# A change to a kernel

A Trainium2 kernel in raw Bass. Each change is traced through the code before it is run; then its result is given, and at the end why.

## The inputs

From the reference program:

~~~python
kernel_name = 'mk_cond_resid_d4_seqx_r4_1e3813'
~~~

The reference program's inputs, by name, type and shape:

~~~text
x: float32 [16, 256, 256]
cond_1024: float32 [16, 256]
L0_cond_Wx: float32 [256, 256]
L0_cond_Wh: float32 [256, 256]
L0_cond_b: float32 [256]
L1_cond_Wx: float32 [256, 1024]
L1_cond_Wh: float32 [256, 1024]
L1_cond_b: float32 [1024]
L2_cond_gate_w: float32 [768, 4]
L2_cond_gate_b: float32 [4]
L2_cond_time_w: float32 [256, 8]
L2_cond_time_b: float32 [8]
L2_cond_ew1: float32 [4, 256, 1024]
L2_cond_eb1: float32 [4, 1024]
L2_cond_ew2: float32 [4, 1024, 256]
L2_cond_eb2: float32 [4, 256]
L2_cond_sw1: float32 [256, 1024]
L2_cond_sb1: float32 [1024]
L2_cond_sw2: float32 [1024, 256]
L2_cond_sb2: float32 [256]
L3_cond_base_up: float32 [256, 256]
L3_cond_base_down: float32 [256, 256]
L3_cond_ln_gamma: float32 [256]
L3_cond_ln_beta: float32 [256]
L3_cond_W1: float32 [256, 256]
L3_cond_bias1: float32 [256]
L3_cond_W2: float32 [256, 8192]
L3_cond_bias2: float32 [8192]
~~~

## The kernel

This version passes the check below. Parts that the changes do not touch are left out, as marked.

~~~python
from contextlib import ExitStack
import concourse.bass as bass
import numpy as np
from concourse import mybir
F32 = mybir.dt.float32
F16 = mybir.dt.float16
I32 = mybir.dt.int32
ALU = mybir.AluOpType
ACT = mybir.ActivationFunctionType
AX_X = mybir.AxisListType.X
P = 128
B, T, D = 16, 256, 256
# ... lines 13 to 19 stand in the diff
SHARED = E
F = 1024
M = F // P
R = 8
K3 = 3 * R
Q = 4
HI, LO = 0, 1
# ... lines 27 to 33 left out
SEGMENTS = [(0, HEAD), (HEAD, WRIST), (WRIST, T)]
IG_TILES = [0, 1, 6, 7]
F_TILES = [2, 3]
O_TILES = [4, 5]
NIG = len(IG_TILES)
TURNS = T // H
F_SLOTS, O_SLOTS = 4, 2
def build_program(nc, a, out, scratch):
    ctx = ExitStack()
    with ctx:
        def sb(name, shape, dt):
            return ctx.enter_context(nc.sbuf_tensor(name, shape, dt))
        def sem(name):
            return ctx.enter_context(nc.semaphore(name))
        X = sb("X", [P, C, B, T], F32)
        XHL = sb("XHL", [P, 2, C, B, T], F16)
        WE = sb("WE", [P, 2 * (E + 1), 2, C * F], F16)
# ... lines 51 to 61 left out
        AW1 = before_sw2[:, 2 * C * D:3 * C * D].rearrange("p (c n) -> p c n", c=C)
# ... lines 63 to 67 left out
        idf = sb("idf", [P, P], F32)
        id64 = sb("id64", [P, P], F16)
        XR = seq[:, 10240:11264].rearrange("p (h c t b) -> p h c t b", h=2, c=C, t=U)
# ... lines 71 to 80 left out
        ig = sb("ig", [P, C * B], F32)
# ... lines 82 to 103 left out
        condT = sb("condT", [P, C, B], F32)
# ... lines 105 to 108 left out
        cond = sb("cond", [B, D], F32)
        sq, ln = gel[0:B, 0, :], gel[0:B, 1, :]
# ... lines 111 to 113 left out
        lnT = sb("lnT", [P, C, B], F32)
# ... lines 115 to 119 left out
        bank = [ctx.enter_context(nc.psum_tensor(f"bank{i}", [P, 512], F32)) for i in range(8)]
# ... lines 121 to 127 stand in the diff
            n = int(np.prod(shape))
# ... lines 129 to 134 left out
        before = late(E, E, B)
# ... lines 136 to 139 left out
        tmp_bm, b1sel = late(2, B, M), late(2, B, M)
# ... lines 141 to 148 stand in the diff
        low = [stage[1][0:K3, 512 * i:512 * (i + 1)].bitcast(F16) for i in range(4)]
        adead = WE[:].rearrange("p j h n -> p (j h n)")
# ... lines 151 to 159 left out
        early_f = dead[:, 3 * C * D:4 * C * D].rearrange("p (c n) -> p c n", c=C)
        EARLY = ((0, 0), (0, 1), (1, 0))
        EARLY_PAIR = B // 2 - 2
# ... lines 163 to 171 stand in the diff
            pe_h a_g v_gh v_gl pe_d v_y
# ... lines 173 to 177 left out
        PIECE = 256
        N_RNN, N_LSTM, N_MATRIX = 1, 16, 8
# ... lines 180 to 185 left out
        def lstm_piece(i):
            w, c, gate = i // 8, i // 4 % 2, i % 4
            scale = (S_LSTM, S_LSTM / 2)[w] * (2 if gate == 3 else 1)
            at = slice(gate * D, (gate + 1) * D)
            return (stage[w][:, (i % 8) * PIECE:(i % 8 + 1) * PIECE], scale, LW[:, HI, w, c, at], LW[:, LO, w, c, at])
# ... lines 191 to 194 left out
        def expert_piece(j, i):
            at = slice(i * PIECE, (i + 1) * PIECE)
            part_ = lambda h: WE[:, bass.ds(j, 1), h, at].rearrange("p o n -> p (o n)")
            return stage[0][:, at], S_W1, part_(HI), part_(LO)
        PIECES = 2 * E * N_MATRIX
        def low_block(it):
            return 1 <= it <= 2 * E
        def expert_window(it, u):
# ... lines 203 to 206 left out
                return None
# ... lines 208 to 215 stand in the diff
            return b * 4 + (16 - 4 * r)
        cols = lambda name, k: a[name].rearrange("(m p) -> p m", p=P)
        def small_tables(engine):
# ... lines 219 to 227 left out
            for dst, src in small:
                engine.dma_start(dst, src).then_inc(s["ld_small"], 16)
        def adapter_steps(engine, step):
            first, turns = 3, 2
# ... lines 232 to 239 left out
        def _(sp):
            with nc.allow_non_contiguous_dma(reason="small tables, once"):
                sp.dma_start(cond[:, :], a["cond_1024"]).then_inc(s["ld_cond"], 16)
                wide = lambda w: w.rearrange("(c p) n -> p c n", p=P)
                def load_x(half, quarter):
# ... lines 245 to 252 stand in the diff
                for row in (0, 32):
                    sp.dma_start(bias_rows[row:row + 1, 0:4 * D],
                                 a["L1_cond_b"].rearrange("(a n) -> a n", a=1)).then_inc(s["ld_bias"], 16)
                    sp.dma_start(bias_rows[row:row + 1, 4 * D:5 * D],
                                 a["L0_cond_b"].rearrange("(a n) -> a n", a=1)).then_inc(s["ld_bias"], 16)
# ... lines 258 to 265 stand in the diff
                small_tables(sp)
                sp.wait_ge(s["v_wlo"], N_RNN + N_LSTM // 2)
                sp.dma_start(stage[0][:, :].rearrange("p (c n) -> p c n", c=C), wide(a["L2_cond_sw1"])
                             ).then_inc(s["ld_stage0"], 16)
                sp.wait_ge(s["v_wlo"], LSTM_SPLIT)
                sp.dma_start(stage[1][:, :].rearrange("p (m n) -> p m n", m=M), wide(a["L2_cond_sw2"])
                             ).then_inc(s["ld_stage1"], 16)
                def load_piece(i):
                    j, k = divmod(i, N_MATRIX)
                    sp.wait_ge(s["v_wlo"], SHARED_SPLIT + i + 1 - N_MATRIX if j else LSTM_SPLIT + k + 1)
                    src = a[("L2_cond_ew1", "L2_cond_ew2")[j % 2]][j // 2]
                    at = slice(k * PIECE, (k + 1) * PIECE)
                    if j % 2 == 0:
                        c, cols_ = divmod(k * PIECE, F)
                        src = src[c * P:(c + 1) * P, cols_:cols_ + PIECE]
                    else:
                        src = src[k * P:(k + 1) * P, :]
                    sp.dma_start(stage[0][:, at], src).then_inc(s[f"ld_e{k}"], 16)
                def load_low_part(j, k):
                    if k == 0:
                        if j == 0:
                            sp.wait_ge(s["v_wlo"], SHARED_SPLIT)
                        else:
                            sp.wait_ge(s["pe_w2"], j)
# ... lines 290 to 317 left out
                for g in range(Q * C):
                    for place, h in enumerate((HI, LO, HI) if g // C in LEFT else (HI, HI, LO)):
                        for t in range(4):
                            at = g % C * P + t * LOW_D
                            dst = scratch[place, :, g // C, at:at + LOW_D].rearrange("(b r) d -> b r d", r=R)
# ... lines 323 to 327 left out
            def store_out(b, slot):
                sp.wait_ge(s["a_out"], b * 2 + 2)
                sp.dma_start(out[bass.ds(b, 1), :, :].rearrange("o (k p) d -> p (o k) d", p=P),
                             y4[:, slot]).then_inc(s[f"st_out{slot}"], 16)
            def step(b, r, prev, this, next1, next2):
                if not isinstance(b, int) or b + 4 < B:
                    sp.wait_ge(s["pe_e1"], b + 1)
# ... lines 335 to 340 left out
            for slot in range(2):
                sp.wait_ge(s[f"st_out{slot}"], 16 * (B // 2))
        @block.gpsimd
        def _(pool):
            nc.gpsimd.memset(idf[:], 0.0).then_inc(s["g_const"], 1)
            nc.gpsimd.memset(id64[:], 0.0).then_inc(s["g_const"], 1)
            nc.gpsimd.memset(bias_rows[:], 0.0).then_inc(s["g_const"], 1)
            pool.wait_ge(s["g_const"], 3)
            for ident, one in ((idf, 1.0), (id64, S_AD)):
# ... lines 350 to 371 stand in the diff
                pool.wait_ge(s["p_x1"], H * k + H)
                for c in range(C):
                    x = X[:, c, :, k * H:(k + 1) * H].rearrange("p b t -> p t b")
                    if part_ == HI:
                        nc.gpsimd.tensor_copy(xs[:, HI, c, at, :], x).then_inc(s["p_x1h"], 1)
                    else:
                        pool.wait_ge(s["p_x1h"], C * k + c + 1)
                        nc.gpsimd.tensor_tensor(xs[:, LO, c, at, :], x, xs[:, HI, c, at, :], ALU.subtract
                                                ).then_inc(s["p_x1l"], 1)
            pool.wait_ge(s["a_xr"], 1)
            nc.gpsimd.tensor_tensor(XR[:, LO, 0], X[:, 0, :, 0:U].rearrange("p b t -> p t b"),
# ... lines 383 to 401 stand in the diff
            for e in range(E):
                hot = oh[:, :, e].rearrange("p k (b o) -> p k b o", o=1).to_broadcast([P, 2, B, M])
# ... lines 404 to 424 left out
            pool.wait_ge(s["v_y"], 2 * NB + 2)
# ... lines 426 to 433 left out
            def x3_lo(b, slot):
                pool.wait_ge(s["a_x3"], b + 1)
                x = X[:, :, bass.ds(b, 1), :].rearrange("p c o t -> p c (o t)")
                TT(X3[:, slot, LO], x, X3[:, slot, HI], ALU.subtract).then_inc(s["p_x3"], 1)
# ... lines 438 to 440 left out
        @block.scalar
# ... lines 442 to 447 stand in the diff
                                 (AW1[:, :, :], a["L3_cond_W1"].rearrange("(c p) n -> p c n", p=P))):
                    act.dma_start(dst, src).then_inc(s["ld_first"], 16)
            act.wait_ge(s["v_ln"], 1)
            nc.scalar.activation(st[:, 1:2], st[:, 3:4], ACT.Sqrt).then_inc(s["a_ln"], 1)
# ... lines 452 to 464 stand in the diff
            weight_hi(rnn_piece())
            for m in range(C):
# ... lines 467 to 487 stand in the diff
                nc.scalar.activation(RH[:, r % 2, HI], z, ACT.Tanh, scale=1 / S_RNN).then_inc(s["a_rh"], 1)
# ... lines 489 to 504 left out
            def seed(place_, tiles, done):
                n = tiles.stop - tiles.start
                act.wait_ge(s["p_gate_bias"], 5)
                nc.scalar.activation(place_.rearrange("p (m t) -> p m t", t=H * B),
                                     gate_bias[:, tiles].rearrange("p (m o) -> p m o", o=1).to_broadcast(
# ... lines 510 to 516 stand in the diff
# ... lines 517 to 522 left out
            def seed_ig(n):
                turn = n // H
                if n % H == H - 1 and turn < TURNS - 2:
                    act.wait_ge(s["a_tc"], n + 1)
# ... lines 527 to 532 stand in the diff
# ... lines 533 to 544 left out
            def shared_hi(tile, m):
                act.wait_ge(s["pe_d"], tile - 3)
# ... lines 547 to 557 stand in the diff
                    piece += 1
            def block_steps(it, first, last, matrix=False):
                for u in range(U):
                    lstm_gates(it, u)
                    if not first and u > 0:
                        for m in done_tiles(it, u - 1):
# ... lines 564 to 583 stand in the diff
                        if i == 0:
                            act.wait_ge(s["v_const"], 6)
# ... lines 586 to 658 left out
        def _(dve):
# ... lines 660 to 670 left out
            def weight_lo(n, piece):
# ... lines 672 to 681 stand in the diff
            V.memset(c2[:], 0.0).then_inc(s["v_const"], 1)
# ... lines 683 to 688 left out
            V.tensor_scalar(st[:, 3:4], st[:, 2:3], 1.0 / D, 1e-5, ALU.mult, ALU.add).then_inc(s["v_ln"], 1)
# ... lines 690 to 696 stand in the diff
            link(V.tensor_scalar(cond2[:], flat, 2.0, None, ALU.mult))
            link(V.tensor_copy(lasth(RH, HI), flat))
# ... lines 699 to 713 stand in the diff
                link(V.tensor_scalar(bias_hi[:, lo:hi_], bias_rows[:, lo:hi_], scale, None, ALU.mult))
                link(V.tensor_copy(bias_pad[0:1, lo:hi_], bias_hi[0:1, lo:hi_]))
# ... lines 716 to 738 left out
            def x_lo(blk, c):
                dve.wait_ge(s["a_xr"], 2 * blk + c)
                V.tensor_tensor(XR[:, LO, c], X[:, c, :, blk * U:(blk + 1) * U].rearrange("p b t -> p t b"),
                                XR[:, HI, c], ALU.subtract).then_inc(s["v_xl"], 1)
# ... lines 743 to 746 left out
            def split_g(tile, m):
# ... lines 748 to 750 left out
                dve.wait_ge(s["v_gh"], tile + 1 - (NB + 1) * M)
# ... lines 752 to 759 stand in the diff
            def lstm_step(blk, u, rnn=True):
                n = blk * U + u
                slot = u % 2
                hh = LH[:, slot, HI].rearrange("p c b -> p (c b)")
                hl = LH[:, slot, LO].rearrange("p c b -> p (c b)")
                ti, tg = [tig[:, 2 * k:2 * k + 2, :].rearrange("p c b -> p (c b)") for k in range(2)]
                x = X[:, :, :, bass.ds(blk * U + u, 1)].rearrange("p c b o -> p (c b o)")
                dve.wait_ge(s["a_ig"], n + 1)
                if n:
                    dve.wait_ge(s["v_c2"], n)
                V.scalar_tensor_tensor(ig[:], ti, 1.0, tg, ALU.add, ALU.mult)
                dve.wait_ge(s["a_f"], n + 1)
                V.scalar_tensor_tensor(fc[:], tf[:], 1.0, c2[:], ALU.add, ALU.mult).then_inc(s["v_fc"], 1)
                dve.wait_ge(s["pe_o"], n + 1)
                o_slot = n // H % O_SLOTS * 2 * C * H * B
                V.reduce_sum(oz[:], OB[:, o_slot:o_slot + 2 * C * H * B].rearrange(
                    "p (a m t b) -> p m t b a", a=2, m=C, t=H)[:, :, u % H], AX_X).then_inc(s["v_oz"], 1)
# ... lines 777 to 783 stand in the diff
                    dve.wait_ge(s["v_x2"], n)
                V.scalar_tensor_tensor(h2[:], to[:], 1.0, tc[:], ALU.add, ALU.mult).then_inc(s["v_h2"], 1)
# ... lines 786 to 798 stand in the diff
            weight_lo(0, rnn_piece())
# ... lines 800 to 813 stand in the diff
            def cut_sums(h, ks):
                if h == HI:
                    dve.wait_ge(s["v_x2p"], 2 * (U // H) * (NB - 1))
                for k in ks:
                    lo, hi_ = spans[k]
                    free(V.reduce_sum(part[:, h, k, :], xhl[:, h, :, lo:hi_], AX_X))
            def seg_sums():
                dve.wait_ge(s["v_sum"], 2 * (NB - 1))
# ... lines 822 to 832 left out
            def means2():
# ... lines 834 to 837 left out
            def silu_cond():
# ... lines 839 to 841 left out
            def last_weights():
# ... lines 843 to 846 left out
            def modulation():
# ... lines 848 to 853 left out
# ... lines 854 to 860 stand in the diff
                V.tensor_tensor(low_f[:], low_bank, low_bias[:], ALU.add).then_inc(s["v_low"], 1)
            def low_lo(g, k):
                dve.wait_ge(s["a_low"], g + 1)
                r = slice(k * R // 2, (k + 1) * R // 2)
                part_ = lambda h: rows[:, h, bass.ds(g, 1)].rearrange("p o r d -> p (o r) d")[:, r]
                V.scalar_tensor_tensor(part_(LO), low_f[:].rearrange("p (d r) -> p r d", r=R)[:, r], S_LOW, part_(HI),
# ... lines 867 to 878 stand in the diff
# ... lines 879 to 1066 left out
        def _(pe):
            MM = nc.tensor.matmul
# ... lines 1069 to 1073 left out
            pe.sem_inc(s["pe_d"], M)
# ... lines 1075 to 1122 stand in the diff
                    z = RB[:, m * G * B:(m + 1) * G * B]
                    MM(z, bias_pad[:, 4 * D + m * P:4 * D + (m + 1) * P], ones_pad[:, 0:G * B],
                       start=(m == 0), stop=False, skip_group_check=True)
                    for c in range(C):
# ... lines 1127 to 1134 stand in the diff
                    rnn_x(blk, r // G)
                if n > 0:
                    pe.wait_ge(s["a_rh"], n)
                for m in range(C):
# ... lines 1139 to 1150 stand in the diff
                                      start=False, stop=(c == C - 1), skip_group_check=True)
                    last.then_inc(s["pe_r"], 1)
                    return
                for m in range(C):
                    for c in range(C):
                        last = MM(z[:, :, m, r % G], RW[:, HI, 1, c, m * P:(m + 1) * P], RH[:, old, :, c],
                                  start=False, stop=(c == C - 1), skip_group_check=True)
                last.then_inc(s["pe_r"], 1)
            def lstm_step(blk, u):
# ... lines 1160 to 1178 left out
                for i, tile in enumerate(IG_TILES):
                    for c in range(C):
# ... lines 1181 to 1187 stand in the diff
                        MM(z_f[:, i], w(HI, c, tile), LH[:, old, HI, c], start=False, stop=False, skip_group_check=True)
                        MM(z_f[:, i], w(LO, c, tile), LH[:, old, HI, c], start=False, stop=False, skip_group_check=True)
# ... lines 1190 to 1218 left out
            def shared_hidden(blk, m, halves=range(C)):
                tile = blk * M + (M + m)
# ... lines 1221 to 1226 stand in the diff
                hidden(tile, lambda h, c: SW1[:, h, c, m * P:(m + 1) * P],
                       lambda h, c: XHL[:, h, c, :, bass.ds(blk * U, U)], HB[m % 2], free, halves)
            def shared_down(blk, m, halves=range(C)):
                if m == 0 and 0 in halves:
                    pe.wait_ge(s["v_y"], 2 * blk + 2)
                    if blk == 0:
                        pe.wait_ge(s["v_wlo"], SHARED_SPLIT)
# ... lines 1234 to 1253 left out
            def ig_x(turn, i):
                pe.wait_ge(s["p_x1l"], C * (turn + 1))
                if turn >= 2:
                    pe.wait_ge(s["a_ig_seed"], turn - 1)
                lstm_x(IG[turn % 2][:, i * H * B:(i + 1) * H * B], IG_TILES[i], turn, turn < 2, i == 0)
            def f_x(turn, i, n):
                pe.wait_ge(s["p_x1l"], C * (turn + 1))
                if turn >= F_SLOTS:
                    pe.wait_ge(s["a_f_seed"], turn - 3)
                if turn:
                    pe.wait_ge(s["a_f"], n + 1)
                at = (turn % F_SLOTS * C + i) * H * B
                lstm_x(FB[:, at:at + H * B], F_TILES[i], turn, turn < F_SLOTS, turn == i == 0)
# ... lines 1267 to 1284 left out
            pe.wait_ge(s["v_wlo"], N_RNN)
            pe.wait_ge(s["v_const"], 5)
# ... lines 1287 to 1308 stand in the diff
                for k in range(2):
# ... lines 1310 to 1320 left out
            def last_logits():
                pe.wait_ge(s["v_sum"], 2 * NB)
# ... lines 1323 to 1326 left out
            def spread_logits():
                pe.wait_ge(s["v_gate"], 2)
                MM(RB[:, P:P + E * B], ones_e[:, :], lg_diag[:].rearrange("p e b -> p (e b)"), start=True, stop=True,
                   skip_group_check=True).then_inc(s["pe_gate"], 1)
# ... lines 1331 to 1341 stand in the diff
                            if kind == "h":
                                shared_hidden(it - 1, m, halves)
# ... lines 1344 to 1349 stand in the diff
                            low_rank(it - 1, LOW_WINDOWS.index(u), (it - 1) * M + (M + done))
# ... lines 1351 to 1366 left out
            pe.wait_ge(s["a_g"], (NB + 1) * M)
# ... lines 1368 to 1422 left out
            def step(b, r, prev, this, next1, next2):
# ... lines 1424 to 1441 left out
                if prev:
# ... lines 1443 to 1452 left out
                    for tt in range(2):
                        for l in range(C):
                            last = three(bank[2 + tt][:, 0:256], lambda h: MH[:, 1 - slot, h, l, tt * P:(tt + 1) * P],
# ... lines 1456 to 1463 stand in the diff
    stream = [(kind, m, c) for kind, m in jobs for c in range(C)]
# ... lines 1465 to 1476 left out
def done_tiles(it, u):
# ... lines 1478 to 1495 stand in the diff
# ... lines 1496 to 1498 left out
GELU_SET = "gelu_and_others"
def kernel(**inputs):
# ... lines 1501 to 1510 left out
    scratch = nc.dram_tensor("scratch", (3, B * R, Q, D), F16, kind="Internal").ap()
# ... lines 1512 to 1514 left out
~~~

## The check

Each version is built for the chip and then run in the instruction-level simulator with its race detector on. The run must end, and the outputs must be finite and agree with the reference within bounds. A version can fail by a data race, a semaphore race, a deadlock, NaN or inf, wrong values, a read of memory that it has not written, or a refusal by the build. The simulator fills memory that was never written with NaN and refuses most reads of bytes that still belong to an earlier tile.

## Change 1, to the kernel above

~~~diff
--- before.py
+++ after.py
@@ -13,7 +13,7 @@
 C = D // P
 U = 16
 NB = T // U
-PAIR_FROM = 1
+LAG = 8
 G = 8
 H = 4
 E = 4
@@ -121,7 +121,7 @@
         IG, FB, OB = bank[0:2], bank[2], bank[3]
         RB, HB, YB = bank[4], bank[5:7], bank[7]
         low_bank = HB[0][:, 256:256 + LOW_N]
-        x_bank = [bank[0:4], [*bank[5:8], bank[1]]]
+        x_bank, cond_bank = bank[5:7], bank[7]
         mid_bank = [bank[0:2], bank[6:8]]
         place = [0]
         def late(*shape):
@@ -141,8 +141,9 @@
         tmp_y = late(C, 3 * B)
         ybias = late(C, 3, B)
         idx_f = late(2, B)
-        xhl_flat = XHL[:].rearrange("p h c b t -> p (h c b t)")
-        xin = xhl_flat.bitcast(F32).rearrange("p (s b d) -> p s b d", s=2, b=B)
+        x_home = WE[:, E:2 * E].rearrange("p j h n -> p (j h n)")
+        xin = x_home.bitcast(F32).rearrange("p (s b d) -> p s b d", s=2, b=B)
+        xin_first = WE[:, 0, 0, 0:4 * D].bitcast(F32).rearrange("p (s d) -> p s d", s=2)
         w2_in = stage[1].rearrange("p (c n) -> p c n", c=C)
         dead = stage[0]
         down, up, upT = [dead[:, i * C * D:(i + 1) * C * D].rearrange("p (c n) -> p c n", c=C) for i in range(3)]
@@ -163,9 +164,9 @@
         mid = fdead[:, 2048:3072].rearrange("p (s c t) -> p s c t", s=2, c=C)
         y4 = fdead[:, 3072:4096].rearrange("p (s k d) -> p s k d", s=2, k=2)
         names = """ld_stage0 ld_stage1 ld_e0 ld_e1 ld_e2 ld_e3 ld_e4 ld_e5 ld_e6 ld_e7 ld_small ld_first ld_cond ld_bias ld_rnn
-            ld_x0 ld_x1 ld_x2 ld_x3 ld_x4 ld_x5 ld_x6 ld_x7
+            ld_xf ld_x0 ld_x1 ld_x2 ld_x3 ld_x4 ld_x5 ld_x6 ld_x7
             ld_updown ld_low0 ld_low1 ld_low2 ld_low3 st_scratch st_out0 st_out1
-            a_whi v_wlo g_const v_const pe_x a_x v_x
+            a_whi v_wlo g_const v_const pe_xf a_xf v_xf pe_x a_x v_x
             pe_cond v_cond a_cond v_gate pe_gate a_gate v_xr v_x2p v_sum
             a_xr p_xr v_xl pe_rx pe_r v_rz a_rh  p_rlo p_x1 p_x1h p_x1l
             ld_gate_bias p_gate_bias a_ig_seed a_f_seed a_o_seed pe_ig pe_f pe_o v_oz a_ig a_f v_fc v_c2 a_tc v_hh v_h2 v_hl v_x2
@@ -208,8 +209,17 @@
             before_ = min(it - 1, 2 * E) * len(EXPERT_LOW) + max(it - 1 - 2 * E, 0) * len(EXPERT)
             i = before_ + windows.index(u)
             return i if i < PIECES else None
-        def x_tiles(half, i):
-            return X[:, i % C, 4 * (i // C):4 * (i // C) + 4, half * P:(half + 1) * P]
+        def x_tile(k):
+            half, i = divmod(k, 8)
+            lo = 0 if half else U
+            return (X[:, i % C, 4 * (i // C):4 * (i // C) + 4, half * P + lo:(half + 1) * P],
+                    x_bank[k % 2][:, :].rearrange("p (b t) -> p b t", b=4)[:, :, lo:])
+        def first_tile(c):
+            return X[:, c, :, 0:U], x_bank[c][:, 0:B * U].rearrange("p (b t) -> p b t", b=B)
+        def load_first(engine, batches):
+            for b in batches:
+                engine.dma_start(xin_first[U * (b % G):U * (b % G) + U, b // G, :], a["x"][b, 0:U, :]
+                                 ).then_inc(s["ld_xf"], 16)
         def in_slot(b, slot):
             return b * 8 + (16 - 8 * slot)
         def in_quarter(b, r):
@@ -245,8 +255,7 @@
                     some = slice(4 * quarter, 4 * quarter + 4)
                     sp.dma_start(xin[:, half, some, :], a["x"][some, half * P:(half + 1) * P, :].rearrange("b t d -> t b d")
                                  ).then_inc(s[f"ld_x{half * 4 + quarter}"], 16)
-                for quarter in range(4):
-                    load_x(0, quarter)
+                load_first(sp, range(G))
                 for w, name in enumerate(("L0_cond_Wx", "L0_cond_Wh")):
                     sp.dma_start(rnn_raw[:, w], wide(a[name])).then_inc(s["ld_rnn"], 16)
                 sp.wait_ge(s["g_const"], 3)
@@ -258,8 +267,9 @@
                 for w, name in enumerate(("L1_cond_Wx", "L1_cond_Wh")):
                     sp.dma_start(stage[w][:, :].rearrange("p (c n) -> p c n", c=C), wide(a[name])
                                  ).then_inc(s[f"ld_stage{w}"], 16)
-                for quarter in range(4):
-                    load_x(1, quarter)
+                for half in range(2):
+                    for quarter in range(4):
+                        load_x(half, quarter)
                 for i, tile in [*enumerate(IG_TILES), *enumerate(O_TILES, NIG), *enumerate(F_TILES, NIG + 2 * C)]:
                     sp.dma_start(gate_bias[:, i:i + 1], a["L1_cond_b"][tile * P:(tile + 1) * P].rearrange("(p o) -> p o", o=1)
                                  ).then_inc(s["ld_gate_bias"], 16)
@@ -350,22 +360,20 @@
                 nc.gpsimd.affine_select(out=ident[:], in_=ident[:], compare_op=ALU.not_equal, fill=one,
                                         base=0, pattern=[[-1, P]], channel_multiplier=1
                                         ).then_inc(s["g_const"], 1)
-            def rnn_step(blk, r):
-                n = blk * U + r
-                slot = r % 2
-                x = X[:, :, :, blk * U + r]
+            def rnn_step(n):
+                slot = n % 2
+                x = X[:, :, :, n]
+                if n in (U, P):
+                    pool.wait_ge(s["a_x"], 4 * (1 + n // P))
+                    pool.wait_ge(s["v_x"], 4 * (1 + n // P))
                 pool.wait_ge(s["a_rh"], n + 1)
                 nc.gpsimd.tensor_tensor(RH[:, slot, LO], rf[:, slot], RH[:, slot, HI], ALU.subtract
                                         ).then_inc(s["p_rlo"], 1)
                 nc.gpsimd.tensor_tensor(x, x, rf[:, slot], ALU.add).then_inc(s["p_x1"], 1)
-                if n >= H and n % H < 2:
-                    split_x1(n // H - 1, n % H)
-                if blk == 0 and r in X_LO_FIRST:
-                    x_lo(1, X_LO_FIRST.index(r))
-            def x_lo(blk, c):
-                pool.wait_ge(s["a_xr"], 2 * blk + c)
-                nc.gpsimd.tensor_tensor(XR[:, LO, c], X[:, c, :, blk * U:(blk + 1) * U].rearrange("p b t -> p t b"),
-                                        XR[:, HI, c], ALU.subtract).then_inc(s["p_xr"], 1)
+                if n % H == H - 1:
+                    split_x1(n // H, HI)
+                if n >= H and n % H == 0:
+                    split_x1(n // H - 1, LO)
             def split_x1(k, part_):
                 xs = XS[:, k * H // G % 2]
                 at = slice(k * H % G, k * H % G + H)
@@ -383,19 +391,17 @@
                                     XR[:, HI, 0], ALU.subtract).then_inc(s["p_xr"], 1)
             pool.wait_ge(s["v_xr"], 2)
             pool.wait_ge(s["p_xr"], 1)
-            for r in range(U):
-                rnn_step(0, r)
+            for n in range(LAG):
+                rnn_step(n)
             pool.wait_ge(s["ld_gate_bias"], 16 * 8)
             g, o = slice(C, NIG), slice(NIG, NIG + C)
             for part_, scale in ((slice(0, C), S_LSTM), (g, 2 * S_LSTM), (o, S_LSTM), (bias_f, S_LSTM)):
                 nc.gpsimd.tensor_scalar(gate_bias[:, part_], gate_bias[:, part_], scale, None, ALU.mult
                                         ).then_inc(s["p_gate_bias"], 1)
             nc.gpsimd.memset(gate_bias[:, NIG + C:NIG + 2 * C], 0.0).then_inc(s["p_gate_bias"], 1)
-            for it in range(NB - 1):
-                for r in range(U):
-                    rnn_step(it + 1, r)
-            for part_ in (HI, LO):
-                split_x1(T // H - 1, part_)
+            for n in range(LAG, T):
+                rnn_step(n)
+            split_x1(T // H - 1, LO)
             pool.wait_ge(s["v_oh"], 1)
             TT = nc.gpsimd.tensor_tensor
             steps = 0
@@ -442,6 +448,7 @@
         def _(act):
             act.sem_inc(s["a_g"], M)
             with nc.allow_non_contiguous_dma(reason="small tables, once"):
+                load_first(act, range(G, B))
                 for dst, src in ((gamma[:, :], a["L3_cond_ln_gamma"].partition_broadcast(B)),
                                  (beta[:, :], a["L3_cond_ln_beta"].partition_broadcast(B)),
                                  (bias1[:, :], cols("L3_cond_bias1", C)),
@@ -452,13 +459,15 @@
             def weight_hi(piece):
                 view, scale, hi, _lo = piece
                 nc.scalar.activation(hi, view, ACT.Copy, scale=scale).then_inc(s["a_whi"], 1)
-            def x_first_half(i):
-                act.wait_ge(s["pe_x"], i + 1)
-                nc.scalar.activation(x_tiles(0, i), bank[i % 4][:, :].rearrange("p (b t) -> p b t", b=4), ACT.Copy
-                                     ).then_inc(s["a_x"], 1)
-            for i in (0, 2, 4, 6):
-                x_first_half(i)
-            act.wait_ge(s["a_x"], 4)
+            def x_out(k):
+                act.wait_ge(s["pe_x"], k + 1)
+                dst, src = x_tile(k)
+                nc.scalar.activation(dst, src, ACT.Copy).then_inc(s["a_x"], 1)
+            nc.scalar.preload_act_table_set(GELU_SET)
+            act.wait_ge(s["pe_xf"], 1)
+            dst, src = first_tile(0)
+            nc.scalar.activation(dst, src, ACT.Copy).then_inc(s["a_xf"], 1)
+            act.wait_ge(s["a_xf"], 1)
             nc.scalar.activation(XR[:, HI, 0], X[:, 0, :, 0:U].rearrange("p b t -> p t b"), ACT.Copy
                                  ).then_inc(s["a_xr"], 1)
             act.wait_ge(s["ld_rnn"], 32)
@@ -467,21 +476,21 @@
                 if m == 0:
                     act.wait_ge(s["pe_cond"], 3)
                     act.wait_ge(s["ld_first"], 16 * N_FIRST)
-                hid = bank[4][:, 64 + m * B:64 + (m + 1) * B].rearrange("p (o b) -> p o b", o=1).to_broadcast([P, 2, B])
+                hid = cond_bank[:, 64 + m * B:64 + (m + 1) * B].rearrange("p (o b) -> p o b", o=1).to_broadcast([P, 2, B])
                 nc.scalar.activation(hidT[:, m], hid, ACT.Gelu,
                                      bias=bias1[:, m:m + 1]).then_inc(s["a_cond"], 1)
             nc.scalar.preload_act_table_set(GELU_TANH_SET)
             act.wait_ge(s["v_cond"], 1)
             nc.scalar.activation(tcond[:, :], condT[:, :, :].rearrange("p c b -> p (c b)"), ACT.Tanh, scale=0.5
                                  ).then_inc(s["a_cond"], 1)
-            def rnn_step(blk, r):
-                n = blk * U + r
-                if blk < PAIR_FROM:
+            def rnn_step(n):
+                r = n % U
+                if n < LAG:
                     z = RB[:, 0:C * G * B].rearrange("p (m t b) -> p m t b", m=C, t=G)[:, :, r % G]
                     act.wait_ge(s["pe_r"], n + 1)
                 else:
                     z = rz[:]
-                    act.wait_ge(s["v_rz"], n + 1 - PAIR_FROM * U)
+                    act.wait_ge(s["v_rz"], n + 1 - LAG)
                 if not isinstance(n, int) or n >= 2:
                     act.wait_ge(s["p_x1"], n - 1)
                 nc.scalar.activation(rf[:, r % 2], z, ACT.Tanh, scale=1 / S_RNN)
@@ -510,7 +519,7 @@
                                          [P, n, H * B]), ACT.Copy).then_inc(s[done], 1)
             def seed_f(n):
                 turn = n // H
-                if n % H == 2 and 2 <= turn < TURNS - 2:
+                if n % H == 1 and 2 <= turn < TURNS - 2:
                     act.wait_ge(s["a_tc"], n + 1)
                     slot = (turn + 2) % F_SLOTS
                     seed(FB[:, slot * C * H * B:(slot + 1) * C * H * B], bias_f, "a_f_seed")
@@ -527,6 +536,8 @@
                     seed(IG[turn % 2][:, 0:NIG * H * B], bias_ig, "a_ig_seed")
             def x_hi(blk, c):
                 act.wait_ge(s["pe_rx"], 2 * blk)
+                act.wait_ge(s["a_x"], 4 if blk < NB // 2 else 8)
+                act.wait_ge(s["v_x"], 4 if blk < NB // 2 else 8)
                 nc.scalar.activation(XR[:, HI, c], X[:, c, :, blk * U:(blk + 1) * U].rearrange("p b t -> p t b"),
                                      ACT.Copy).then_inc(s["a_xr"], 1)
             def gelu(tile, m, scale, bias, banks):
@@ -547,11 +558,9 @@
                 nc.scalar.activation(GH[:, m % 4, HI], HB[m % 2][:, 0:256], ACT.Gelu_apprx_tanh,
                                      scale=1 / S_W1, bias=sb1[:, m:m + 1]).then_inc(s["a_g"], 1)
             piece = 0
-            for r in range(U):
-                rnn_step(0, r)
-                if r in X_HI_FIRST:
-                    x_hi(1, X_HI_FIRST.index(r))
-                for _ in range(LSTM_PIECES[r]):
+            for n in range(LAG):
+                rnn_step(n)
+                for _ in range(LSTM_PIECES[n]):
                     if piece % 8 == 0:
                         act.wait_ge(s[f"ld_stage{piece // 8}"], 16)
                     weight_hi(lstm_piece(piece))
@@ -564,20 +573,24 @@
                             shared_hi(it * M + m, m)
                     i = expert_window(it, u)
                     if i is not None:
+                        if i == E * N_MATRIX:
+                            act.wait_ge(s["pe_x"], 16)
                         act.wait_ge(s[f"ld_e{i % N_MATRIX}"], 16 * (i // N_MATRIX + 1))
                         weight_hi(expert_piece(i // N_MATRIX, i % N_MATRIX))
                     lstm_cell(it, u)
                     seed_f(it * U + u)
                     seed_o(it * U + u)
-                    if not last:
-                        rnn_step(it + 1, u)
+                    if it * U + u + LAG < T:
+                        rnn_step(it * U + u + LAG)
                     if not first:
                         for m in done_tiles(it, u):
                             shared_full(it * M + m, m)
                     seed_ig(it * U + u)
-                    x_at = X_HI_LOW if low_block(it) else X_HI
-                    if it < NB - 2 and u in x_at:
-                        x_hi(it + 2, x_at.index(u))
+                    if it < NB - 1 and u in X_HI:
+                        x_hi(it + 1, X_HI.index(u))
+                    for k in X_OUT[u] if first else ():
+                        if k % 2 == 0:
+                            x_out(k)
                     for i in SHARED_PIECES[u] if first else ():
                         if i % N_MATRIX == 0:
                             act.wait_ge(s[f"ld_stage{i // N_MATRIX}"], 32)
@@ -672,10 +685,10 @@
                 view, scale, hi, lo = piece
                 dve.wait_ge(s["a_whi"], n + 1)
                 V.scalar_tensor_tensor(lo, view, scale, hi, ALU.mult, ALU.subtract).then_inc(s["v_wlo"], 1)
-            def x_out(half, i):
-                dve.wait_ge(s["pe_x"], half * 8 + i + 1)
-                V.tensor_copy(x_tiles(half, i), x_bank[half][i % 4][:, :].rearrange("p (b t) -> p b t", b=4)
-                              ).then_inc(s["v_x"], 1)
+            def x_out(k):
+                dve.wait_ge(s["pe_x"], k + 1)
+                dst, src = x_tile(k)
+                V.tensor_copy(dst, src).then_inc(s["v_x"], 1)
             V.memset(bias_pad[:], 0.0).then_inc(s["v_const"], 1)
             V.memset(ones_pad[:], 1.0).then_inc(s["v_const"], 1)
             V.memset(ones_e[:, :], 1.0).then_inc(s["v_const"], 1)
@@ -690,7 +703,7 @@
             dve.wait_ge(s["a_ln"], 1)
             link(V.reciprocal(st[:, 0:1], st[:, 1:2]))
             dve.wait_ge(s["pe_cond"], 1)
-            V.tensor_copy(condT[:].rearrange("p c b -> p (c b)"), bank[4][:, 0:C * B]).then_inc(s["v_cond"], 1)
+            V.tensor_copy(condT[:].rearrange("p c b -> p (c b)"), cond_bank[:, 0:C * B]).then_inc(s["v_cond"], 1)
             dve.wait_ge(s["v_cond"], 1)
             flat = condT[:].rearrange("p c b -> p (c b)")
             lasth = lambda H, part: H[:, 1, part].rearrange("p c b -> p (c b)")
@@ -699,15 +712,14 @@
             link(V.tensor_tensor(lasth(RH, LO), flat, lasth(RH, HI), ALU.subtract))
             link(V.tensor_copy(lasth(LH, HI), cond2[:]))
             V.tensor_tensor(lasth(LH, LO), cond2[:], lasth(LH, HI), ALU.subtract).then_inc(s["v_cond"], 1)
-            x_out(0, 1)
-            x_out(0, 3)
+            dve.wait_ge(s["pe_xf"], 1)
+            dst, src = first_tile(1)
+            V.tensor_copy(dst, src).then_inc(s["v_xf"], 1)
+            dve.wait_ge(s["v_xf"], 1)
+            V.tensor_copy(XR[:, HI, 1], X[:, 1, :, 0:U].rearrange("p b t -> p t b")).then_inc(s["v_xr"], 1)
             dve.wait_ge(s["ld_first"], 16 * N_FIRST)
             link(V.scalar_tensor_tensor(ln[:, :], ln[:, :], st[:, 0:1], gamma[:, :], ALU.mult, ALU.mult))
             V.tensor_tensor(ln[:, :], ln[:, :], beta[:, :], ALU.add).then_inc(s["v_ln"], 1)
-            for i in (5, 7):
-                x_out(0, i)
-            dve.wait_ge(s["pe_cond"], 2)
-            V.tensor_copy(lnT[:].rearrange("p c b -> p (c b)"), bank[4][:, C * B:2 * C * B]).then_inc(s["v_cond"], 1)
             dve.wait_ge(s["ld_bias"], 64)
             dve.wait_ge(s["v_const"], 4)
             def bias_parts(lo, hi_, scale):
@@ -752,8 +764,6 @@
                 V.tensor_tensor(GH[:, m % 4, LO], gel[:, m % 2], GH[:, m % 4, HI], ALU.subtract
                                 ).then_inc(s["v_gl"], 1)
             def rnn_sum(n):
-                if n < PAIR_FROM * U:
-                    return
                 pair = RB[:, :].rearrange("p (a m t b) -> p m t b a", a=2, m=C, t=G)[:, :, n % G]
                 dve.wait_ge(s["pe_r"], n + 1)
                 V.reduce_sum(rz[:], pair, AX_X).then_inc(s["v_rz"], 1)
@@ -777,7 +787,7 @@
                 dve.wait_ge(s["v_fc"], n + 1)
                 V.scalar_tensor_tensor(c2[:], fc[:], 0.5, ig[:], ALU.mult, ALU.add).then_inc(s["v_c2"], 1)
                 if rnn and u % G:
-                    rnn_sum(n + U)
+                    rnn_sum(n + LAG)
                 dve.wait_ge(s["a_tc"], n + 1)
                 V.scalar_tensor_tensor(hh, to[:], 1.0, tc[:], ALU.add, ALU.mult).then_inc(s["v_hh"], 1)
                 if not isinstance(n, int) or n > 0:
@@ -786,13 +796,14 @@
                 dve.wait_ge(s["v_h2"], n + 1)
                 V.tensor_tensor(hl, h2[:], hh, ALU.subtract).then_inc(s["v_hl"], 1)
                 if rnn and u % G == 0:
-                    rnn_sum(n + U)
+                    rnn_sum(n + LAG)
                 dve.wait_ge(s["p_x1"], n + 1)
                 V.scalar_tensor_tensor(x, h2[:], 0.5, x, ALU.mult, ALU.add).then_inc(s["v_x2"], 1)
-            dve.wait_ge(s["v_x"], 4)
-            V.tensor_copy(XR[:, HI, 1], X[:, 1, :, 0:U].rearrange("p b t -> p t b")).then_inc(s["v_xr"], 1)
             bias_parts(4 * D, 5 * D, S_RNN)
             dve.sem_inc(s["v_const"], 1)
+            dve.wait_ge(s["pe_cond"], 2)
+            V.tensor_copy(lnT[:].rearrange("p c b -> p (c b)"), cond_bank[:, C * B:2 * C * B]
+                          ).then_inc(s["v_cond"], 1)
             dve.wait_ge(s["v_xr"], 1)
             V.tensor_tensor(XR[:, LO, 1], X[:, 1, :, 0:U].rearrange("p b t -> p t b"),
                             XR[:, HI, 1], ALU.subtract).then_inc(s["v_xr"], 1)
@@ -800,14 +811,8 @@
             bias_parts(0, 3 * D, S_LSTM)
             bias_parts(3 * D, 4 * D, 2 * S_LSTM)
             dve.sem_inc(s["v_const"], 1)
-            piece = 0
-            for r in range(U):
-                rnn_sum(r)
-                for _ in range(LSTM_PIECES[r]):
-                    weight_lo(N_RNN + piece, lstm_piece(piece))
-                    piece += 1
-                if r in X_STEPS:
-                    x_out(1, r - X_STEPS[0])
+            for piece in range(N_LSTM):
+                weight_lo(N_RNN + piece, lstm_piece(piece))
             cut = [HEAD // U, WRIST // U]
             spans = [(cut[0] * U, HEAD), (HEAD, cut[0] * U + U), (cut[1] * U, WRIST), (WRIST, cut[1] * U + U)]
             counts = [T, T - (WRIST - HEAD), T - HEAD]
@@ -854,7 +859,7 @@
             z_e = RB[0:E, 0:3 * B]
             extras = {2: seg_sums, 3: lambda: cut_sums(HI, (0, 1)), 4: lambda: cut_sums(HI, (2, 3)),
                       5: lambda: cut_sums(LO, (0, 1)), 6: lambda: cut_sums(LO, (2, 3)), 7: seg_sums2, 8: means,
-                      9: modulation, 10: means2, 13: last_weights, 1: silu_cond}
+                      10: modulation, 11: means2, 13: last_weights, 1: silu_cond}
             def add_bias(g):
                 dve.wait_ge(s["pe_w2"], g + 1)
                 dve.wait_ge(s["ld_bias2"], g * 64 + 64)
@@ -867,12 +872,14 @@
                                        ALU.mult, ALU.subtract).then_inc(s["v_lowlo"], 1)
             def block_steps(it, first, last, matrix=False):
                 for u in range(U):
-                    lstm_step(it, u, not last)
+                    lstm_step(it, u, it * U + u + LAG < T)
                     if last and u in extras:
                         extras[u]()
-                    x_at = X_LO_LOW if low_block(it) else X_LO
-                    if it < NB - 2 and u in x_at:
-                        x_lo(it + 2, x_at.index(u))
+                    if it < NB - 1 and u in X_LO:
+                        x_lo(it + 1, X_LO.index(u))
+                    for k in X_OUT[u] if first else ():
+                        if k % 2:
+                            x_out(k)
                     if u in QUARTERS:
                         split_x2(it, QUARTERS.index(u))
                     if not first:
@@ -1075,48 +1082,48 @@
             pe.wait_ge(s["g_const"], 5)
             pe.wait_ge(s["ld_cond"], 16)
             for c in range(C):
-                last = nc.tensor.transpose(bank[4][:, c * B:(c + 1) * B], cond[:, c * P:(c + 1) * P], idf[0:B, 0:B])
+                last = nc.tensor.transpose(cond_bank[:, c * B:(c + 1) * B], cond[:, c * P:(c + 1) * P], idf[0:B, 0:B])
             last.then_inc(s["pe_cond"], 1)
-            def transpose_x(half, i):
+            def transpose_x(k):
+                half, i = divmod(k, 8)
                 if i % C == 0:
                     pe.wait_ge(s[f"ld_x{half * 4 + i // C}"], 16)
-                if half == 0 and i >= 4:
-                    pe.wait_ge(s["v_x" if i % 2 else "a_x"], (i - 4) // 2 + 1)
-                elif half == 1 and i < 4:
-                    pe.wait_ge(s["v_x"], 4)
-                    pe.wait_ge(s["a_x"], 4)
-                elif half == 1:
-                    pe.wait_ge(s["v_x"], 4 + i - 3)
-                for k in range(4):
-                    last = nc.tensor.transpose(x_bank[half][i % 4][:, k * P:(k + 1) * P],
-                                               xin[:, half, 4 * (i // C) + k, (i % C) * P:(i % C + 1) * P], idf[:])
+                if k < 2:
+                    pe.wait_ge(s["v_xf" if k % 2 else "a_xf"], 1)
+                else:
+                    pe.wait_ge(s["v_x" if k % 2 else "a_x"], k // 2)
+                for j in range(4):
+                    last = nc.tensor.transpose(x_bank[k % 2][:, j * P:(j + 1) * P],
+                                               xin[:, half, 4 * (i // C) + j, (i % C) * P:(i % C + 1) * P], idf[:])
                 last.then_inc(s["pe_x"], 1)
-            for i in range(8):
-                transpose_x(0, i)
+            pe.wait_ge(s["ld_xf"], 16 * B)
+            for c in range(C):
+                for half in range(2):
+                    last = nc.tensor.transpose(x_bank[c][:, half * P:(half + 1) * P],
+                                               xin_first[:, half, c * P:(c + 1) * P], idf[:])
+            last.then_inc(s["pe_xf"], 1)
             pe.wait_ge(s["v_ln"], 2)
             pe.wait_ge(s["v_cond"], 1)
             for c in range(C):
-                last = nc.tensor.transpose(bank[4][:, (C + c) * B:(C + c + 1) * B], ln[:, c * P:(c + 1) * P],
+                last = nc.tensor.transpose(cond_bank[:, (C + c) * B:(C + c + 1) * B], ln[:, c * P:(c + 1) * P],
                                            idf[0:B, 0:B])
             last.then_inc(s["pe_cond"], 1)
             pe.wait_ge(s["v_cond"], 3)
             pe.wait_ge(s["ld_first"], 16 * N_FIRST)
             for m in range(C):
                 for c in range(C):
-                    last = MM(bank[4][:, 64 + m * B:64 + (m + 1) * B], AW1[:, c, m * P:(m + 1) * P], lnT[:, c, :],
+                    last = MM(cond_bank[:, 64 + m * B:64 + (m + 1) * B], AW1[:, c, m * P:(m + 1) * P], lnT[:, c, :],
                               start=(m == 0 and c == 0), stop=(c == C - 1), skip_group_check=True)
             last.then_inc(s["pe_cond"], 1)
             def rnn_x(blk, g):
-                if blk > 1:
-                    pe.wait_ge(s["v_xl"], (blk - 1) * 2)
-                elif blk:
-                    pe.wait_ge(s["p_xr"], 3)
+                if blk:
+                    pe.wait_ge(s["v_xl"], blk * 2)
                 else:
                     pe.wait_ge(s["v_xr"], 2)
                     pe.wait_ge(s["p_xr"], 1)
                 done = blk * U + g * G
-                if done > PAIR_FROM * U:
-                    pe.wait_ge(s["v_rz"], done - PAIR_FROM * U)
+                if done > LAG:
+                    pe.wait_ge(s["v_rz"], done - LAG)
                 elif done:
                     pe.wait_ge(s["a_rh"], done)
                 for m in range(C):
@@ -1127,8 +1134,8 @@
                         last = three(z, lambda h: RW[:, h, 0, c, m * P:(m + 1) * P],
                                      lambda h: XR[:, h, c, g * G:(g + 1) * G].rearrange("p t b -> p (t b)"), False)
                 last.then_inc(s["pe_rx"], 1)
-            def rnn_step(blk, r):
-                n = blk * U + r
+            def rnn_step(n):
+                blk, r = divmod(n, U)
                 old = (r + 1) % 2
                 z = RB[:, :].rearrange("p (a m t b) -> p a m t b", a=2, m=C, t=G)
                 if r % G == 0 and n > 0:
@@ -1139,12 +1146,12 @@
                     for c in range(C):
                         MM(z[:, 0, m, r % G], RW[:, LO, 1, c, m * P:(m + 1) * P], RH[:, old, HI, c],
                            start=False, stop=False, skip_group_check=True)
-                        if blk < PAIR_FROM:
+                        if n < LAG:
                             MM(z[:, 0, m, r % G], RW[:, HI, 1, c, m * P:(m + 1) * P], RH[:, old, HI, c],
                                start=False, stop=False, skip_group_check=True)
                 if n > 0:
                     pe.wait_ge(s["p_rlo"], n)
-                if blk < PAIR_FROM:
+                if n < LAG:
                     for m in range(C):
                         for c in range(C):
                             last = MM(z[:, 0, m, r % G], RW[:, HI, 1, c, m * P:(m + 1) * P], RH[:, old, LO, c],
@@ -1181,7 +1188,7 @@
                         last = MM(z_ig[:, i], w(HI, c, tile), LH[:, old, LO, c], start=False, stop=(c == C - 1),
                                   skip_group_check=True)
                 last.then_inc(s["pe_ig"], 1)
-                if u % H == 3 and 2 <= turn < TURNS - 2:
+                if u % H == 2 and 2 <= turn < TURNS - 2:
                     pe.wait_ge(s["a_f_seed"], turn - 1)
                 for i, tile in enumerate(F_TILES):
                     for c in range(C):
@@ -1221,6 +1228,8 @@
                 def free():
                     if blk == 0 and m == 0:
                         pe.wait_ge(s["v_wlo"], LSTM_SPLIT + N_MATRIX)
+                        pe.wait_ge(s["a_x"], 8)
+                        pe.wait_ge(s["v_x"], 8)
                     if m == 0:
                         pe.wait_ge(s["v_x2p"], 2 * (U // H) * (blk + 1))
                     pe.wait_ge(s["a_g"], tile - 1)
@@ -1287,22 +1296,24 @@
             pe.wait_ge(s["v_cond"], 3)
             pe.wait_ge(s["a_cond"], 2)
             rnn_x(0, 0)
-            for r in range(U):
-                rnn_step(0, r)
-                if r in X_STEPS:
-                    transpose_x(1, r - X_STEPS[0])
-                if r >= FIG_STEP:
-                    if r == FIG_STEP:
-                        pe.wait_ge(s["v_wlo"], N_RNN + N_LSTM // 2)
-                        pe.wait_ge(s["v_const"], 6)
-                    if r - FIG_STEP < NIG:
-                        ig_x(0, r - FIG_STEP)
-                    else:
-                        f_x(0, r - FIG_STEP - NIG, 0)
+            for n in range(LAG):
+                rnn_step(n)
+                if n == LAG - 3:
+                    pe.wait_ge(s["v_wlo"], N_RNN + N_LSTM // 2)
+                    pe.wait_ge(s["v_const"], 6)
+                    ig_x(0, 0)
+                    ig_x(0, 1)
+                elif n == LAG - 2:
+                    ig_x(0, 2)
+                    ig_x(0, 3)
+                elif n == LAG - 1:
+                    f_x(0, 0, 0)
+                    f_x(0, 1, 0)
             for i in range(C):
                 o_x(0, i, 0)
+            for k in X_OUT[0]:
+                transpose_x(k)
             pe.wait_ge(s["v_wlo"], LSTM_SPLIT)
-            pe.wait_ge(s["v_x"], 12)
             def modulation():
                 pe.wait_ge(s["v_seg"], 1)
                 pe.wait_ge(s["a_rh"], T)
@@ -1331,11 +1342,11 @@
             def block_steps(it, first, last, matrix=False):
                 for u in range(U):
                     lstm_step(it, u)
-                    if not last:
-                        rnn_step(it + 1, u)
-                    elif u == 7:
+                    if it * U + u + LAG < T:
+                        rnn_step(it * U + u + LAG)
+                    elif u == 9:
                         modulation()
-                    elif u == 12:
+                    elif u == 13:
                         logits()
                     if not first:
                         for kind, m, halves in fills(it)[u]:
@@ -1344,6 +1355,9 @@
                             else:
                                 shared_down(it - 1, m, halves)
                     next_x(it * U + u)
+                    if first and u + 1 < U:
+                        for k in X_OUT[u + 1]:
+                            transpose_x(k)
                     if matrix:
                         if u in LOW_WINDOWS:
                             done = [m for kind, m, _ in sum(fills(it)[:u], []) if kind == "h" and m % 2 == 0][-1]
@@ -1456,8 +1470,8 @@
                                          lambda h: weff[1 - slot, 1][:, h, l, :], False, l == C - 1)
                         last.then_inc(s["pe_out"], 1)
             adapter_steps(pe, step)
-HALVES = [0, 2, 3, 2, 2, 3, 2, 2, 0, 2, 3, 2, 2, 3, 2, 2]
-HALVES_LOW = [0, 2, 3, 2, 3, 3, 2, 3, 0, 2, 3, 2, 1, 1, 2, 3]
+HALVES = [0, 3, 2, 1, 3, 2, 2, 3, 0, 3, 2, 1, 3, 2, 2, 3]
+HALVES_LOW = [0, 3, 2, 1, 3, 2, 2, 3, 1, 3, 3, 1, 2, 1, 2, 3]
 def fill_table(halves_):
     jobs = [("h", 0), ("h", 1)] + [job for m in range(2, M) for job in (("h", m), ("d", m - 2))]
     jobs += [("d", M - 2), ("d", M - 1)]
@@ -1478,18 +1492,15 @@
     return [m for kind, m, halves in fills(it)[u] if kind == "h" and C - 1 in halves]
 N_SCRATCH = 16 * Q * C * 3 * 4
 N_FIRST, N_SMALL = 4, 14
-LSTM_PIECES = [0, 0, 2, 2] + [1] * 12
-X_STEPS = list(range(4, 12))
-X_HI_FIRST, X_LO_FIRST = (11, 12), (13, 14)
-X_HI, X_LO = (10, 14), (11, 15)
-X_HI_LOW, X_LO_LOW = (9, 13), (10, 15)
-FIG_STEP = 10
+LSTM_PIECES = [2] * LAG
+X_HI, X_LO = (4, 6), (5, 7)
+X_OUT = [(2 * u, 2 * u + 1) if u < 4 else (u,) if u >= 8 else () for u in range(U)]
 QUARTERS = (4, 9, 14)
-X_TILES = [[("f", 0)], [("f", 1), ("o", 0), ("o", 1)], [("ig", 0)], [("ig", 1), ("ig", 2), ("ig", 3)],
-           [("f", 0), ("f", 1)], [("o", 0)], [("o", 1), ("ig", 0), ("ig", 1)], [("ig", 2), ("ig", 3)]]
-EXPERT, EXPERT_LOW = (1, 5, 8, 13), (1, 6, 9, 12, 14)
+X_TILES = [[], [], [("f", 0), ("f", 1), ("o", 0)], [("ig", 0), ("ig", 1), ("ig", 2), ("ig", 3), ("o", 1)],
+           [], [("f", 0), ("f", 1), ("o", 0)], [("o", 1), ("ig", 0), ("ig", 1)], [("ig", 2), ("ig", 3)]]
+EXPERT, EXPERT_LOW = (1, 11, 13, 15), (1, 9, 12, 14, 15)
 SUMS, SUMS_LAST, ADD_Y = (0, 3), (0, 1), (1, 2)
-SHARED_PIECES = [(u,) for u in range(U - 2)] + [(U - 2, U - 1), ()]
+SHARED_PIECES = [(), (), (), (0,), (1,), (2, 3), (4,), (5,), (6,), (7,), (8, 9), (10,), (11, 12), (13,), (14,), (15,)]
 LOW_N = 256
 LOW_D = LOW_N // R
 LOW_WINDOWS = (12, 13)
~~~

### Trace

1. The hunks, in order.
- Constants: `PAIR_FROM = 1` becomes `LAG = 8`.
- Banks: `x_bank` becomes banks 5-6 and `cond_bank` bank 7.
- `xin` moves from XHL to `WE[:, E:2 * E]`; `xin_first` is new in WE j=0.
- Semaphores `ld_xf pe_xf a_xf v_xf` are new.
- Helpers `x_tile`, `first_tile` and `load_first`. The SP and ACT queues load the first 16 time steps separately.
- Pool: `rnn_step(n)`, the timing of `split_x1`, and no Pool `x_lo` any more.
- ACT: first tile, `x_out(k)`, the `cond_bank` read, `rnn_step(n)`, `seed_f` at `n % H == 1`, extra waits in `x_hi`, and `pe_x` 16 before expert piece 32.
- DVE: first tile, `rnn_sum(n + LAG)`, the lnT copy moved, `x_out`, `x_lo(it + 1)`.
- PE: transposes, `rnn_x`/`rnn_step`, the `a_f_seed` wait at `u % H == 2`, waits before HB, the prologue loop.
- Tables: `X_TILES`, `X_OUT`, `X_HI`, `X_LO`, and the fill, expert and shared tables.

2. Shapes of the new input homes. `WE[:, 4:8]` is 4·2·2048 = 16384 F16, or 8192 F32, and s·b·d = 2·16·256 = 8192. `xin_first` is 1024 F16, or 512 F32 = 2·256. Batch b lands at partitions 16·(b % 8), half b // 8, so transposed column half·128 + partition equals 16b + t. That matches `"p (b t) -> p b t"`. All 16 loads are awaited by `pe.wait_ge(s["ld_xf"], 16 * B)`: 8 on SP, 8 on ACT.

3. Does an expert weight overwrite `xin` too soon? j=4 starts at piece 4·8 = 32, and ACT runs `act.wait_ge(s["pe_x"], 16)` there; DVE's low part follows `a_whi`. j=0 is written by ACT after its `pe_xf` wait. Closed for the printed users of WE.

4. Banks 5 and 6. `X_OUT` names k = 0..7 at u = 0..3 and 8..15 at u = 8..15. `transpose_x(2)` waits `a_x` 1, which is tile 0's copy; k=3 waits `v_x` 1; k=15 waits `v_x` 7, which is tile 13. k=0 and 1 wait `a_xf` and `v_xf`. The first hidden matmul waits `a_x` 8 and `v_x` 8. Reader and writer of each bank are ordered.

5. Does X reach its readers? `x_hi(1, 0)` at block 0, u=4 waits `pe_rx` 2 (the second `rnn_x` is issued in `rnn_step(8)`, u=0) and 4 copies from each engine (done at u=0..3). `x_hi(1, 0)` makes `a_xr` 2 and `x_hi(1, 1)` makes it 3, matching `x_lo`'s 2·blk + c. `rnn_x(1, 0)` at u=8 waits `v_xl` 2, from u=5 and u=7. Pool waits at n=16 for 4 and at n=128 for 8. These counts agree.

6. The RNN pair change. At n=8, `rnn_x(0, 1)` waits `a_rh` 8, and its `start=(m == 0)` clears bank 4's bits, so the a=1 half is first overwritten and then accumulated. At n=16 it waits `v_rz` 8, the sums of n=8..15. ACT at n=8 waits `v_rz` 1. In the last block u=7 gives n=255 and u=8 issues none. No gap appears.

7. XS. `split_x1(k, HI)` now runs at n = 4k+3 and overwrites turn k-4. That n passes PE at LSTM step 4k-5, after turn k-4's steps 4k-16..4k-13, and the matmul-to-`a_rh` chain carries the order. The LO part of turn k comes at n = 4k+4, from LSTM step 4k-4, so tiles for turn k can be built in steps 4k-3..4k-1. Example: `f_x(1, ...)` at step 2 needs `p_x1l` 4, given by Pool's n=8. No deadlock here.

8. `LSTM_PIECES` sums to 16. PE at n=5 waits `v_wlo` 9, whose pieces ACT issues by n=3, and DVE runs them without needing an RNN sum. The prologue closes. For `cond_bank`, lnT is the third `v_cond`, and PE's `v_cond` 3 precedes the hidden matmuls.

9. FB is one PSUM bank (bank 2) with two writers. PE writes it in the recurrent F matmuls and in `f_x`. ACT writes it in `seed`, called by `seed_f`, for another slot. The Trainium skill's PSUM page states that TensorE and ScalarE on one bank and quadrant at once collide even at disjoint columns, and that the hardware neither arbitrates nor stalls. So the seed needs an order against every PE write of bank 2.

10. In the starting version the seed ran at n % 4 == 2, PE waited `a_f_seed` at n % 4 == 3, and f tiles stood at entries 0, 1 and 4. Those fall in phases 0 and 1 of a turn, before the seed step and after the previous wait. This reads `next_x(it * U + u)` as taking entry n % 8; its body is left out.

11. Which turn does `f_x` build? If turn n // 4 + 2, the starting table would wait in phase 0 for a seed issued in phase 2 of the same turn, which could never come. So it is n // 4 + 1. The new lag agrees: step 7 shows that the x1 parts of a later turn would not exist.

12. New positions: seed in phase 1, PE wait in phase 2 (`if u % H == 2 and 2 <= turn < TURNS - 2`), f tiles at entries 2 and 5. Entry 2 follows the wait, so it is ordered. Entry 5 is phase 1, the seed's own step.

13. Run n=13 (block 0, u=13). ACT: turn 3, 13 % 4 = 1, waits `a_tc` 14, then seeds slot (3+2) % 4 = 1 of bank 2, raising `a_f_seed` to 2. PE: after `lstm_step` and `rnn_step(21)`, `next_x(13)` calls `f_x(4, 0, 13)` and `f_x(4, 1, 13)`, writing slot 0 of bank 2. Its waits are `p_x1l` 10, `a_f_seed` turn - 3 = 1, and `a_f` 14. The value 1 came from the seed at n=9, so the seed at n=13 is not awaited.

14. Could another chain order them? `a_f` 14 is ACT's forget-gate read, before the cell tanh and the seed. `p_x1l` 10 needs `a_rh` 21, issued at LSTM step 12. In the other direction, the seed needs `a_tc` 14, which rests on PE's gate matmuls of step 13; those precede `f_x`. PE's next `a_f_seed` wait is in `lstm_step` at n=14, after `f_x`. No printed wait closes the pair, and it recurs at n=21, 29 and so on.

15. The other seeds. `seed_ig` in phase 3 writes `IG[turn % 2]` while `ig_x` of the next turn writes the other bank. The body of `seed_o` is left out and is not judged.

16. Forecast: the new homes, counts and X hand-off hold as printed. The fault is the pair in bank 2: `f_x` at table entry 5 against the seed moved to phase 1, with nothing between them from n=13 on. A PSUM bank conflict reported as a data race is the expected failure. The remaining doubt is the left-out body of `next_x`.

Verdict before the run: it fails with a data race (chance of passing: 22 in 100).

### Result

The version failed with a data race.

~~~text
PsumBankConflict: PSUM bank conflict (core 0): Activation WRITE(bank2) and the earlier PE WRITE(bank2) both use PSUM bank 2, partitions 0-31, and nothing orders them: the earlier instruction is PE instruction #1158 and engine Activation is only synchronized with PE instructions through #1138.
Prior Instruction I-16532 :  PE Matmult out=[dt.float32@bank2_set+64:[[512, 128], [1, 64]]] in=[dt.float16@seq_set+11648:[[12288, 128], [1, 64]], dt.float16@seq_set+1408:[[12288, 128], [1, 128]]] start_tensor_calc=False stop_tensor_calc=False tile_size=(128, 128) tile_position=(0, 0) 
Current Instruction I-2198 : ACT Activation wait:S[p_gate_bias]>=5 out=[dt.float32@bank2_set+128:[[512, 128], [1, 128]]] in=[dt.float32@gate_bias_set+8:[[10, 128], [1, 2], [0, 64]], 0, 1, 0] func=ActivationFunctionType.Copy  update:S[a_f_seed]++1
~~~

## Trying a fix

Steps 12 to 14 found it. PE's write at bank2+64 is slot 0, tile 1, from `f_x(4, 1, 13)`; Activation's write at bank2+128, 128 wide, is the slot 1 seed of n=13. Entry 5 of `X_TILES` has to leave the seed's phase and follow the `a_f_seed` wait of phase 2.

~~~diff
--- before.py
+++ after.py
@@ -1498,5 +1498,5 @@
 QUARTERS = (4, 9, 14)
 X_TILES = [[], [], [("f", 0), ("f", 1), ("o", 0)], [("ig", 0), ("ig", 1), ("ig", 2), ("ig", 3), ("o", 1)],
-           [], [("f", 0), ("f", 1), ("o", 0)], [("o", 1), ("ig", 0), ("ig", 1)], [("ig", 2), ("ig", 3)]]
+           [], [("o", 0)], [("f", 0), ("f", 1), ("o", 1), ("ig", 0), ("ig", 1)], [("ig", 2), ("ig", 3)]]
 EXPERT, EXPERT_LOW = (1, 11, 13, 15), (1, 9, 12, 14, 15)
 SUMS, SUMS_LAST, ADD_Y = (0, 3), (0, 1), (1, 2)
~~~

At n=14 `lstm_step` waits `a_f_seed` 2, so the seed of n=13 precedes both f tiles. The next seed, at n=17, waits `a_tc` 18, which rests on later PE matmuls. Turn 4 still gets its tiles before step 16, and every tile keeps its count. The o and ig tiles do not move. The new risk is small; what remains is a second fault later in the run, in the new fill or expert tables, or in left-out bodies. Chance of passing: 70 in 100.

The patched version passed the check.

The pass fits the cause: with both f tiles in entry 6, PE waits for the seed of n=13 before it writes them, which cures the fault by order in the program and quiets no check. Nothing of the change is taken back; the f tiles come one step later in odd turns. The other f entry, 2, already follows the wait. The try rests on the trace's reading of `next_x`, whose body is left out. The patched version was not run on a chip.

## Why change 1 failed

The deciding rule is on the Trainium skill's PSUM page, and the message reports its breach: two engines must not use one bank and quadrant at once, disjoint columns included. In the starting kernel the seed at `n % H == 2` came after the f tiles of phases 0 and 1, and its `a_tc` wait covered them; PE's wait in phase 3 covered its later writes.

By that page, overlap on a chip raises `PSUM_COLLISION` and mostly drops the ScalarE write; not run.

The trace in hindsight. Steps 12 to 14 decided it: the seed in phase 1, f tiles at entry 5, `a_f_seed` 1 against 2, and no other chain. The message bears out the pair at n=13.

Steps 10 and 11 rested on a guess at the left-out body of `next_x`; the printed addresses and the repair agree with "n // 4 + 1". For this check, the pass answers the doubts about the parts that steps 2 to 8 went through. It also covers step 15's unseen `seed_o`, since the patched version leaves the o tiles in the entries that the change gave them. The trace named no second fault, and the run of the patched version showed none.

To carry over. When a seed into a PSUM bank, or a matmul that writes that bank, is moved to another step, check each matmul that writes the bank in the seed's partition quadrants, other column slots included, for a wait or a chain of waits, in either direction, that orders it against that very seed. A wait satisfied by an earlier seed does not order the new one.
